# A change to a kernel

A Trainium2 kernel in Tile for eight cores. Each change is traced through the code before it is run; then its result is given, and at the end why.

## The inputs

From the reference program:

~~~python
kernel_name = 'mk_decoder_preln_d1_seqx_r4_e54141'
~~~

The reference program's inputs, by name, type and shape, before any split over the cores:

~~~text
x: bfloat16 [2, 512, 1024]
ctx_4096: bfloat16 [2, 1024, 1024]
L0_attn_Wq: bfloat16 [1024, 1024]
L0_attn_Wk: bfloat16 [1024, 256]
L0_attn_Wv: bfloat16 [1024, 256]
L0_attn_Wo: bfloat16 [1024, 1024]
L0_xattn_x1_scale: bfloat16 [1]
L0_xattn_x1_zp: bfloat16 [1]
L0_xattn_x2_scale: bfloat16 [1]
L0_xattn_x2_zp: bfloat16 [1]
L0_ffn_weight: bfloat16 [1024, 1024]
L0_ffn_bias: bfloat16 [1024]
~~~

## The kernel

This version passes the check below.

~~~python
import ml_dtypes
import numpy as np
import concourse.bass as bass
import concourse.tile as tile
from concourse import mybir
from concourse.libnrt import (
    PhysicalAddress,
    get_dma_mask_from_physical,
    logical_to_physical_core_id,
)
F32 = mybir.dt.float32
BF16 = mybir.dt.bfloat16
FP16 = mybir.dt.float16
I32 = mybir.dt.int32
I16 = mybir.dt.int16
U8 = mybir.dt.uint8
ALU = mybir.AluOpType
ACTF = mybir.ActivationFunctionType
AX = mybir.AxisListType
ENG = mybir.EngineType
T = 512
D = 1024
NT = 4
KT = 8
HD = 32
P = 128
EPS = 1e-5
CHUNKS = (256, 256, 256, 256)
PIECES = ((0, 0, 512), (1, 0, 256), (1, 256, 256))
SM_SCALE = 1.0 / float(np.sqrt(np.float32(HD)))
NORM2 = 72.0 * float(np.sqrt(HD))
def input_shard_spec():
    return {
        "x": ("core_a", None, None),
        "ctx_4096": ("core_a", ("core_b", "hbm"), None),
        "L0_attn_Wq": (None, ("core_b", "hbm")),
        "L0_attn_Wk": (None, ("core_b", "hbm")),
        "L0_attn_Wv": (None, ("core_b", "hbm")),
        "L0_ffn_weight": (("core_a", "core_b", "hbm"), None),
    }
def _rope_tables():
    inv = 1.0 / 500000.0 ** (np.arange(0, HD, 2, dtype=np.float32) / np.float32(HD))
    f = np.einsum("i,j->ij", np.arange(T, dtype=np.float32), inv.astype(np.float32))
    cos, sin = np.cos(f), np.sin(f)
    tab = np.concatenate([cos, cos, -sin, sin], axis=1).astype(np.float16)
    return np.ascontiguousarray(tab.reshape(NT, P, 2 * HD).transpose(1, 0, 2))
class _Peer:
    def __init__(self, arm):
        self.rank = arm.logical % 8
        self.base = arm.logical - self.rank
        self.node = arm.node_id_4
        self.phys = arm.pa.phys
    def to(self, r):
        ph = logical_to_physical_core_id(self.base + r, self.node, trn_type="TRN2")
        pa = PhysicalAddress.from_phys(ph)
        return pa.rid, pa.pnc, get_dma_mask_from_physical(self.phys, ph)
def _take(mask, taken, n):
    out = 0
    for e in range(16):
        if n and (mask & ~taken) >> e & 1:
            out |= 1 << e
            n -= 1
    assert n == 0
    return out
def kernel(tc: tile.TileContext, ins: dict, outs: list) -> None:
    nc = tc.nc
    x_d, c_d = ins["x"][0], ins["ctx_4096"][0]
    wq_d, wk_d, wv_d, wo_d = (ins["L0_attn_W" + s] for s in "qkvo")
    wf_d, bias_d = ins["L0_ffn_weight"], ins["L0_ffn_bias"]
    out_d = outs[0][:, :, :].rearrange("b t d -> (b t) d")
    rope_d = nc.inline_tensor(_rope_tables(), name="rope_tab")
    identh_d = nc.inline_tensor(np.eye(P, dtype=np.float16), name="identh_tab")
    identb_d = nc.inline_tensor(np.eye(P, dtype=np.float32).astype(ml_dtypes.bfloat16), name="identb_tab")
    with (
        tc.tile_pool(name="per", bufs=1) as per,
        tc.tile_pool(name="wk", bufs=2) as wk,
    ):
        x_sb = per.tile([P, NT, D], BF16, name="x_sb")
        wq = per.tile([P, KT, 256], BF16, name="wq")
        wkv = per.tile([P, 2, KT, 64], BF16, name="wkv")
        wo = per.tile([P, KT, D], BF16, name="wo")
        craw = per.tile([P, 2, D], BF16, name="craw")
        cu8 = per.tile([P, 2, D], U8, name="cu8")
        cq = per.tile([P, 4, 2, D], FP16, name="cq")
        cqu = per.tile([P, 4, 2, D], U8, name="cqu")
        nrm = per.tile([P, NT, 10], F32, name="nrm")
        wf = per.tile([P, D], BF16, name="wf")
        wfi = per.tile([P, D], I16, name="wfi")
        wfh = per.tile([P, D], FP16, name="wfh")
        wfT = per.tile([P, KT, P], FP16, name="wfT")
        wfA = per.tile([P, 8, KT, P], FP16, name="wfA")
        bias_b = per.tile([P, D], BF16, name="bias_b")
        bias_q = per.tile([P, D], I16, name="bias_q")
        xres = per.tile([P, D], BF16, name="xres")
        rope = per.tile([P, NT, 2 * HD], FP16, name="rope")
        ident_b = per.tile([P, P], BF16, name="ident_b")
        ident_h = per.tile([P, P], FP16, name="ident_h")
        sc4 = per.tile([P, 4], BF16, name="sc4")
        sc = per.tile([P, 8], F32, name="sc")
        ones_b = per.tile([P, 1], BF16, name="ones_b")
        eps_t = per.tile([P, 1], F32, name="eps_t")
        cst = per.tile([P, 2], F32, name="cst")
        vaug = per.tile([P, NT, 2, HD + 1], BF16, name="vaug")
        qkT = per.tile([P, 4, NT, P], BF16, name="qkT")
        ctxS = per.tile([P, NT, 2, P], BF16, name="ctxS")
        ctxR = per.tile([P, 4, 2, P], BF16, name="ctxR")
        x1 = per.tile([P, D], F32, name="x1")
        x2 = per.tile([P, D], F32, name="x2")
        xh = per.tile([P, D], FP16, name="xh")
        xc = per.tile([P, D], F32, name="xc")
        qT = per.tile([P, KT, P], FP16, name="qT")
        gath = [per.tile([P, 8, n], BF16, name=f"gath{i}") for i, n in enumerate(CHUNKS)]
        dum = per.tile([P, T], BF16, name="dum")
        def ld_x(t):
            nc.sync.dma_start(out=x_sb[:, t, :], in_=x_d[t * P : (t + 1) * P, :])
        ld_x(0)
        ld_x(1)
        nc.sync.dma_start(out=wq[:], in_=wq_d[:, :].rearrange("(p k) n -> p k n", p=P))
        for i, w_d in enumerate((wk_d, wv_d)):
            nc.sync.dma_start(out=wkv[:, i, :, :], in_=w_d[:, :].rearrange("(p k) n -> p k n", p=P))
        ld_x(2)
        ld_x(3)
        nc.scalar.dma_start(out=ident_b[:], in_=identb_d[:, :])
        nc.scalar.dma_start(out=ident_h[:], in_=identh_d[:, :])
        nc.scalar.dma_start(out=rope[:], in_=rope_d[:, :, :])
        for i, nm in enumerate(("x1_scale", "x1_zp", "x2_scale", "x2_zp")):
            nc.gpsimd.dma_start(
                out=sc4[:, i : i + 1], in_=ins["L0_xattn_" + nm][:].partition_broadcast(P)
            )
        nc.sync.dma_start(out=craw[:], in_=c_d.rearrange("(k p) n -> p k n", p=P))
        nc.sync.dma_start(out=wf[:], in_=wf_d[:, :])
        pid = nc.sync.partition_id()
        nc.sync.dma_start(out=xres[:], in_=x_d[bass.ds((pid & 3) * P, P), :])
        nc.sync.dma_start(out=wo[:], in_=wo_d[:, :].rearrange("(k p) n -> p k n", p=P))
        nc.sync.dma_start(out=bias_b[:], in_=bias_d[:].partition_broadcast(P))
        nc.scalar.preload_act_table_set("natural_log_exp_and_others")
        nc.vector.memset(eps_t[:], EPS)
        nc.vector.memset(cst[:, 0:1], float(np.log(256.0)))
        nc.vector.memset(cst[:, 1:2], -127.5 / 256.0)
        nc.vector.memset(dum[:], 0.0)
        nc.vector.memset(ones_b[:], 1.0)
        nc.vector.memset(vaug[:], 1.0)
        def prep_scalars():
            nc.vector.reciprocal(sc[:, 7:8], sc4[:, 0:1])
            nc.vector.reciprocal(sc[:, 2:3], sc4[:, 2:3])
            nc.gpsimd.tensor_scalar(sc[:, 1:2], sc4[:, 1:2], 1024.0, None, ALU.add)
            nc.gpsimd.tensor_copy(sc[:, 3:4], sc4[:, 3:4])
            nc.gpsimd.tensor_tensor(sc[:, 4:5], sc4[:, 0:1], sc4[:, 2:3], ALU.mult)
            nc.gpsimd.tensor_scalar(sc[:, 5:6], sc[:, 1:2], -1.0, None, ALU.mult)
            nc.gpsimd.tensor_scalar(sc[:, 6:7], sc4[:, 3:4], -1.0, None, ALU.mult)
            nc.scalar.activation(sc[:, 0:1], sc[:, 7:8], ACTF.Ln)
        def ln_stats(srcs):
            st = wk.tile([P, len(srcs), 6], F32, name="bnst", bufs=4)
            for i, s in enumerate(srcs):
                nc.vector.bn_stats(st[:, i, :], s)
            mv = wk.tile([P, 2], F32, name="mv", bufs=4)
            nc.vector.bn_aggr(mv[:], st[:])
            rs = wk.tile([P, 1], F32, name="rs", bufs=4)
            nc.scalar.activation(rs[:], mv[:, 1:2], ACTF.Ln, bias=eps_t[:])
            nc.scalar.activation(rs[:], rs[:], ACTF.Exp, scale=-0.5)
            return mv, rs
        with tc.collective(
            replica_groups=[list(range(8))],
            shared_outs=[wfA[:], ctxR[:], cqu[:]] + [g[:] for g in gath],
            sems=11,
        ) as cc:
            s_wf, s_ctx = cc.sems[0], cc.sems[1]
            s_cq = cc.sems[2]
            s_out = cc.sems[3:11]
            def tile_attention(ps):
                sq = wk.tile([P, NT, 10, HD], BF16, name="sq", bufs=1)
                raw_t = {}
                r_t, tp_t, st_t, rs_t, xn_t, xT_t, mm_t, qk_t, s_t, pt_t, pv_t, cx_t = {}, {}, {}, {}, {}, {}, {}, {}, {}, {}, {}, {}
                def warm(n):
                    wt = ps.tile([P, 384], F32, name="mm", bufs=1)
                    for _ in range(n):
                        nc.tensor.matmul(
                            wt[:], lhsT=dum[:, 0:P], rhs=dum[:, 0:384], start=True, stop=True
                        )
                def stat_a(t):
                    st_t[t] = wk.tile([P, 2, 6], F32, name="bnst", bufs=4)
                    nc.vector.bn_stats(st_t[t][:, 0, :], x_sb[:, t, 0:512])
                def stat_b(t, now=True):
                    nc.vector.bn_stats(st_t[t][:, 1, :], x_sb[:, t, 512:1024])
                    mv = wk.tile([P, 2], F32, name="mv", bufs=4)
                    nc.vector.bn_aggr(mv[:], st_t[t][:])
                    rs = wk.tile([P, 1], F32, name="rs", bufs=4)
                    rs_t[t] = mv, rs
                    if now:
                        rstd_x(t)
                def rstd_x(t):
                    mv, rs = rs_t[t]
                    nc.scalar.activation(rs[:], mv[:, 1:2], ACTF.Ln, bias=eps_t[:])
                    nc.scalar.activation(rs[:], rs[:], ACTF.Exp, scale=-0.5)
                def norm(t):
                    mv, rs = rs_t[t]
                    xn_t[t] = wk.tile([P, D], BF16, name="xn")
                    nc.vector.tensor_scalar(
                        xn_t[t][:], x_sb[:, t, :], mv[:, 0:1], rs[:], ALU.subtract, ALU.mult
                    )
                def norm_pool(t):
                    mv, rs = rs_t[t]
                    nm = wk.tile([P, 1], F32, name="nm")
                    nc.vector.tensor_scalar(nm[:], mv[:, 0:1], rs[:], -1.0, ALU.mult, ALU.mult)
                    xn_t[t] = wk.tile([P, D], BF16, name="xn")
                    nc.gpsimd.tensor_scalar(
                        xn_t[t][:], x_sb[:, t, :], rs[:], nm[:], ALU.mult, ALU.add
                    )
                def trans(t):
                    xnv = xn_t[t][:].rearrange("p (a k) -> p k a", k=KT)
                    xT_t[t] = wk.tile([P, KT, P], BF16, name="xT")
                    tp_t[t] = []
                    for k0, n in ((0, 4), (4, 4)) if t == 0 else ((0, 8),):
                        tp = ps.tile([P, n, P], BF16, name="tp", bufs=2)
                        for k in range(n):
                            nc.tensor.transpose(tp[:, k, :], xnv[:, k0 + k, :], ident_b[:])
                        tp_t[t].append((tp, k0, n))
                def trans_ev(t, *engs):
                    for (tp, k0, n), eng in zip(tp_t[t], engs):
                        eng(xT_t[t][:, k0 : k0 + n, :], tp[:])
                def qkv_q(t):
                    mm_t[t] = ps.tile([P, 384], F32, name="mm", bufs=1)
                    for k in range(KT):
                        nc.tensor.matmul(
                            mm_t[t][:, 0:256], lhsT=xT_t[t][:, k, :], rhs=wq[:, k, :],
                            start=(k == 0), stop=(k == KT - 1),
                        )
                def qkv_kv(t):
                    for k in range(KT):
                        nc.tensor.matmul(
                            mm_t[t][:, 256:384], lhsT=xT_t[t][:, k, :], rhs=wkv[:, :, k, :],
                            start=(k == 0), stop=(k == KT - 1),
                        )
                def evac(t, eng):
                    raw_t[t] = qk_t[t] = wk.tile([P, 384], BF16, name="qk", bufs=3)
                    eng(qk_t[t][:], mm_t[t][:])
                    nc.gpsimd.tensor_copy(
                        vaug[:, t, :, 0:HD], qk_t[t][:, 320:384].rearrange("p (g d) -> p g d", g=2)
                    )
                def norm_sq(t):
                    raw = raw_t[t][:, 0:320].rearrange("p (h d) -> p h d", d=HD)
                    nc.gpsimd.tensor_tensor(sq[:, t, :, :], raw, raw, ALU.mult)
                def norm_sum(t):
                    nc.vector.tensor_reduce(nrm[:, t, :], sq[:, t, :, :], AX.X, ALU.add)
                def ropes(t):
                    qk = qk_t[t][:, 0:320].rearrange("p (a b c) -> p a b c", b=2, c=16)
                    cosb = rope[:, t, 0:HD].unsqueeze(1).to_broadcast([P, 10, HD])
                    r1 = wk.tile([P, 10, HD], BF16, name="r1")
                    r2 = wk.tile([P, 10, 2, 16], BF16, name="r2")
                    nc.vector.tensor_tensor(
                        r1[:], qk.rearrange("p a b c -> p a (b c)"), cosb, ALU.mult
                    )
                    for hf in range(2):
                        sb = rope[:, t, HD + 16 * hf : HD + 16 * hf + 16]
                        sb = sb.unsqueeze(1).to_broadcast([P, 10, 16])
                        nc.vector.tensor_tensor(r2[:, :, hf, :], qk[:, :, 1 - hf, :], sb, ALU.mult)
                    qr = wk.tile([P, 4, P], BF16, name="qr")
                    r2f = r2[:].rearrange("p a b c -> p a (b c)")
                    nc.vector.tensor_tensor(
                        qr[:, 0:2, :].rearrange("p g (h d) -> p (g h) d", d=HD),
                        r1[:, 0:8, :], r2f[:, 0:8, :], ALU.add,
                    )
                    for g in range(2):
                        nc.vector.tensor_tensor(
                            qr[:, 2 + g, :].rearrange("p (h d) -> p h d", d=HD),
                            r1[:, 8 + g, :].unsqueeze(1).to_broadcast([P, 4, HD]),
                            r2f[:, 8 + g, :].unsqueeze(1).to_broadcast([P, 4, HD]),
                            ALU.add,
                        )
                    qk_t[t] = qr
                def qtrans(t):
                    tq = ps.tile([P, 4, P], BF16, name="tp", bufs=2)
                    for i in range(4):
                        nc.tensor.transpose(tq[:, i, :], qk_t[t][:, i, :], ident_b[:])
                    nc.vector.tensor_copy(qkT[:, :, t, :], tq[:])
                def scores(t, j, last=False):
                    g, hh = divmod(j, 2)
                    w = (t + 1) * P
                    s = ps.tile([P, 2, T], F32, name="s", bufs=2)
                    for i in range(t + 1):
                        for h2 in range(2):
                            r = 32 * (2 * hh + h2)
                            nc.tensor.matmul(
                                s[:, h2, i * P : (i + 1) * P],
                                lhsT=qkT[r : r + 32, 2 + g, i, :],
                                rhs=qkT[r : r + 32, g, t, :],
                                start=True, stop=True, tile_position=(r, 0),
                            )
                    pt = wk.tile([P, 2, T], BF16, name="pt", bufs=8)
                    if last:
                        nc.scalar.activation(pt[:, :, w - P : w], s[:, :, w - P : w], ACTF.Exp, scale=SM_SCALE)
                        nc.scalar.activation(pt[:, :, 0 : w - P], s[:, :, 0 : w - P], ACTF.Exp, scale=SM_SCALE)
                    else:
                        nc.scalar.activation(pt[:, :, 0:w], s[:, :, 0:w], ACTF.Exp, scale=SM_SCALE)
                    nc.gpsimd.affine_select(
                        pt[:, :, t * P : w], pt[:, :, t * P : w],
                        pattern=[[0, 2], [1, P]], compare_op=ALU.is_ge, fill=0.0,
                        base=0, channel_multiplier=-1,
                    )
                    pt_t[t, j] = pt
                def values(t, j):
                    g, hh = divmod(j, 2)
                    if j == 0:
                        pv_t[t, 0] = pv_t[t, 1] = ps.tile([P, 8, HD + 1], F32, name="pv", bufs=1)
                    if (t, j) == (NT - 1, 2):
                        pv_t[t, 1] = ps.tile([P, 8, HD + 1], F32, name="mm", bufs=1)
                    for h2 in range(2):
                        for i in range(t + 1):
                            nc.tensor.matmul(
                                pv_t[t, g][:, 2 * j + h2, :],
                                lhsT=pt_t[t, j][:, h2, i * P : (i + 1) * P],
                                rhs=vaug[:, i, g, :],
                                start=(i == 0), stop=(i == t),
                            )
                def context(t, gs=(0, 2)):
                    g0, g1 = gs
                    pv = pv_t[t, g0][:, 4 * g0 : 4 * g1, :]
                    rl = wk.tile([P, 8], F32, name="rl", bufs=3)
                    rl = rl[:, 4 * g0 : 4 * g1]
                    nc.vector.reciprocal(rl.unsqueeze(2), pv[:, :, HD : HD + 1])
                    if t not in cx_t:
                        cx_t[t] = wk.tile([P, 2, P], BF16, name="cx")
                    nc.vector.tensor_tensor(
                        cx_t[t][:, g0:g1, :].rearrange("p g (h d) -> p (g h) d", d=HD),
                        pv[:, :, 0:HD], rl.unsqueeze(2).to_broadcast([P, 4 * (g1 - g0), HD]), ALU.mult,
                    )
                def context_t(t, gs=(0, 2)):
                    g0, g1 = gs
                    tcx = ps.tile([P, 2, P], BF16, name="tp", bufs=2)
                    for g in range(g0, g1):
                        nc.tensor.transpose(tcx[:, g, :], cx_t[t][:, g, :], ident_b[:])
                    nc.vector.tensor_copy(ctxS[:, t, g0:g1, :], tcx[:, g0:g1, :])
                def in_range():
                    g1 = wk.tile([P, NT * 10], BF16, name="g1")
                    nc.vector.tensor_scalar(
                        g1[:], nrm[:].rearrange("p t h -> p (t h)"), NORM2, None, ALU.is_le
                    )
                    cnt = ps.tile([1, NT * 10], F32, name="mm", bufs=1)
                    nc.tensor.matmul(cnt[:], lhsT=ones_b[:], rhs=g1[:], start=True, stop=True)
                    return cnt
                def count(cnt):
                    ok = wk.tile([1, 1], I32, name="ok")
                    with nc.allow_low_precision("counts up to 5120"):
                        nc.vector.tensor_reduce(ok[:], cnt[:], AX.X, ALU.add)
                    return ok
                def exact_attention():
                    mask = per.tile([P, NT, T], BF16, name="mask")
                    nc.gpsimd.memset(mask[:], 0.0)
                    nc.gpsimd.affine_select(
                        mask[:], mask[:], pattern=[[P, NT], [-1, T]], compare_op=ALU.is_ge,
                        fill=-1e30, base=0, channel_multiplier=1,
                    )
                    qkf = qkT[:].rearrange("p g t q -> p (g t) q")
                    with tc.For_i(0, 2 * NT) as m:
                        g, t = (m >> 2) & 1, m & 3
                        q = wk.tile([P, 1, P], BF16, name="qx")
                        k = wk.tile([P, 1, NT, P], BF16, name="kx")
                        v = wk.tile([P, NT, 1, HD + 1], BF16, name="vx")
                        nc.vector.tensor_copy(q[:], qkf[:, bass.ds(m, 1), :])
                        nc.vector.tensor_copy(v[:], vaug[:, :, bass.ds(g, 1), :])
                        nc.vector.tensor_copy(k[:], qkT[:, bass.ds(((m >> 2) & 1) + 2, 1), :, :])
                        pv = ps.tile([P, 4, HD + 1], F32, name="pv", bufs=1)
                        for hh in range(2):
                            s = ps.tile([P, 2, T], F32, name="s", bufs=2)
                            for h2 in range(2):
                                r = 32 * (2 * hh + h2)
                                nc.tensor.matmul(
                                    s[:, h2, :], lhsT=q[r : r + 32, 0, :],
                                    rhs=k[r : r + 32, 0, :, :].rearrange("p t q -> p (t q)"),
                                    start=True, stop=True, tile_position=(r, 0),
                                )
                            sm = wk.tile([P, 2, T], F32, name="sm", bufs=1)
                            mk = mask[:, bass.ds(t, 1), :]
                            nm = wk.tile([P, 2], F32, name="nmax")
                            for h2 in range(2):
                                nc.vector.scalar_tensor_tensor(
                                    sm[:, h2, :], s[:, h2, :], SM_SCALE, mk[:, 0, :], ALU.mult, ALU.add
                                )
                            nc.vector.tensor_reduce(nm[:], sm[:], AX.X, ALU.max)
                            nc.vector.tensor_scalar(nm[:], nm[:], -1.0, None, ALU.mult)
                            pe = wk.tile([P, 2, T], BF16, name="pe", bufs=1)
                            tp = ps.tile([P, 2, NT, P], BF16, name="tp", bufs=2)
                            for h2 in range(2):
                                nc.scalar.activation(
                                    pe[:, h2, :], sm[:, h2, :], ACTF.Exp, bias=nm[:, h2 : h2 + 1]
                                )
                                for i in range(NT):
                                    nc.tensor.transpose(
                                        tp[:, h2, i, :], pe[:, h2, i * P : (i + 1) * P], ident_b[:]
                                    )
                            pT = wk.tile([P, 2, NT, P], BF16, name="pT", bufs=1)
                            nc.vector.tensor_copy(pT[:], tp[:])
                            for h2 in range(2):
                                for i in range(NT):
                                    nc.tensor.matmul(
                                        pv[:, 2 * hh + h2, :], lhsT=pT[:, h2, i, :],
                                        rhs=v[:, i, 0, :],
                                        start=(i == 0), stop=(i == NT - 1),
                                    )
                        rl = wk.tile([P, 4], F32, name="rlx")
                        nc.vector.reciprocal(rl[:].unsqueeze(2), pv[:, :, HD : HD + 1])
                        cx = wk.tile([P, 4, HD], BF16, name="cxx")
                        nc.vector.tensor_tensor(
                            cx[:], pv[:, :, 0:HD], rl[:].unsqueeze(2).to_broadcast([P, 4, HD]), ALU.mult
                        )
                        tcx = ps.tile([P, P], BF16, name="tp", bufs=2)
                        nc.tensor.transpose(tcx[:], cx[:].rearrange("p h d -> p (h d)"), ident_b[:])
                        nc.vector.tensor_copy(
                            ctxS[:, bass.ds(m & 3, 1), bass.ds(g, 1), :],
                            tcx[:].unsqueeze(1).unsqueeze(1),
                        )
                def ffn_bias():
                    nc.gpsimd.tensor_scalar(bias_q[:], bias_b[:], 256.0, 0.0, ALU.mult, ALU.add)
                def ffn_weight():
                    nc.gpsimd.tensor_scalar(wfi[:], wf[:], 256.0, 0.0, ALU.mult, ALU.add)
                    nc.gpsimd.tensor_copy(wfh[:], wfi[:])
                def ffn_weight_t():
                    tw = ps.tile([P, KT, P], FP16, name="tp", bufs=2)
                    for k in range(KT):
                        nc.tensor.transpose(tw[:, k, :], wfh[:, k * P : (k + 1) * P], ident_h[:])
                    nc.scalar.copy(wfT[:], tw[:])
                def ctx_quant(k):
                    nc.gpsimd.tensor_scalar(
                        cu8[:, k, :], craw[:, k, :], sc[:, 2:3], sc[:, 3:4], ALU.mult, ALU.add
                    )
                def ctx_conv(i, eng):
                    dst, src = cq[:, i // 2, i % 2, :], cqu[:, i // 2, i % 2, :]
                    if eng is nc.scalar:
                        eng.activation(dst, src, ACTF.Identity, bias=sc[:, 6:7])
                    else:
                        eng.tensor_scalar(dst, src, sc[:, 6:7], None, ALU.add)
                def ctx_send():
                    for arm in tc.SwitchCoreId([ENG.Pool], n=256):
                        me = _Peer(arm)
                        half = me.rank - me.rank % 4
                        taken, trs = 0, []
                        for j in range(4):
                            rid, pnc, mask = me.to(half + j)
                            m = _take(mask, taken, 4)
                            taken |= m
                            trs.append(
                                bass.RemoteDMATransfer(
                                    dma_engine_mask=m,
                                    srcs=[cu8[:].rearrange("p k n -> p (k n)")],
                                    dsts=[
                                        bass.Dst(
                                            cqu[:, me.rank % 4, :, :].rearrange("p k n -> p (k n)"),
                                            rid=rid, pnc=pnc, write_sem=s_cq.sem,
                                        )
                                    ],
                                )
                            )
                        cc.remote_dma_fused(trs)
                    cc.wait_inc(s_cq, 16, acquire=[cqu[:]])
                def sc2(t, j):
                    scores(t, j)
                    scores(t, j + 1)
                def val2(t, j):
                    values(t, j)
                    values(t, j + 1)
                act, dve = nc.scalar.copy, nc.vector.tensor_copy
                warm(12)
                stat_a(0)
                stat_b(0)
                stat_a(1)
                norm(0)
                stat_b(1)
                trans(0)
                trans_ev(0, dve, act)
                warm(3)
                qkv_q(0)
                qkv_kv(0)
                norm(1)
                prep_scalars()
                ctx_quant(0)
                stat_a(2)
                stat_b(2, False)
                evac(0, act)
                trans(1)
                trans_ev(1, act)
                rstd_x(2)
                warm(4)
                ropes(0)
                qtrans(0)
                norm(2)
                qkv_q(1)
                sc2(0, 0)
                qkv_kv(1)
                ctx_quant(1)
                ctx_send()
                stat_a(3)
                stat_b(3, False)
                evac(1, act)
                trans(2)
                trans_ev(2, act)
                sc2(0, 2)
                norm_sq(0)
                rstd_x(3)
                warm(2)
                ropes(1)
                qtrans(1)
                norm(3)
                qkv_q(2)
                sc2(1, 0)
                norm_sq(1)
                val2(0, 0)
                qkv_kv(2)
                evac(2, dve)
                val2(0, 2)
                trans(3)
                trans_ev(3, act)
                sc2(1, 2)
                ropes(2)
                qtrans(2)
                context(0)
                norm_sum(0)
                sc2(2, 0)
                norm_sq(2)
                qkv_q(3)
                qkv_kv(3)
                sc2(2, 2)
                evac(3, dve)
                val2(1, 0)
                val2(1, 2)
                ropes(3)
                qtrans(3)
                context(1)
                context_t(0)
                norm_sum(1)
                norm_sum(2)
                sc2(3, 0)
                norm_sq(3)
                norm_sum(3)
                cnt = in_range()
                ffn_weight()
                val2(2, 0)
                val2(2, 2)
                context(2)
                scores(3, 2)
                ok = count(cnt)
                context_t(1)
                values(3, 0)
                scores(3, 3, True)
                ffn_bias()
                values(3, 1)
                context_t(2)
                context(3, (0, 1))
                values(3, 2)
                context_t(3, (0, 1))
                values(3, 3)
                context(3, (1, 2))
                context_t(3, (1, 2))
                ok = nc.values_load(
                    ok[0:1, 0:1], engines=[ENG.PE, ENG.Activation, ENG.DVE, ENG.Pool, ENG.SP],
                    min_val=0, max_val=P * NT * 10,
                )
                with tc.If(ok < P * NT * 10):
                    exact_attention()
                for i, eng in enumerate((act, dve, act, dve, act, dve, act, dve)):
                    ctx_conv(i, nc.scalar if eng is act else nc.vector)
                ffn_weight_t()
                warm(4)
            with (
                tc.tile_pool(name="psA", bufs=1, space=bass.MemoryType.PSUM) as ps,
                tc.manual_schedule(engines={ENG.PE, ENG.Activation, ENG.DVE, ENG.Pool}),
            ):
                tile_attention(ps)
            for arm in tc.SwitchCoreId([ENG.Pool], n=256):
                me = _Peer(arm)
                half = me.rank - me.rank % 4
                taken, trs = 0, []
                for j in range(4):
                    rid, pnc, mask = me.to(half + j)
                    m = _take(mask, taken, 4)
                    taken |= m
                    trs.append(
                        bass.RemoteDMATransfer(
                            dma_engine_mask=m,
                            srcs=[ctxS[:, j, :, :].rearrange("p g q -> p (g q)")],
                            dsts=[
                                bass.Dst(
                                    ctxR[:, me.rank % 4, :, :].rearrange("p g q -> p (g q)"),
                                    rid=rid, pnc=pnc, write_sem=s_ctx.sem,
                                )
                            ],
                        )
                    )
                cc.remote_dma_fused(trs)
            cc.wait_inc(s_ctx, 16, acquire=[ctxR[:]])
            inc = cc.remote_dma_broadcast_einops(
                wfA[:].rearrange("p r k o -> p r (k o)"), wfT[:].rearrange("p k o -> p (k o)"),
                remote_sem=s_wf, repeat="R p f -> S p R f",
            )
            cc.wait_inc(s_wf, inc, acquire=[wfA[:]])
            def warm(n):
                for _ in range(n):
                    nc.tensor.matmul(wtile[:], lhsT=dum[:, 0:P], rhs=dum[:], start=True, stop=True)
            def pipeline(items, *stages):
                for i in range(max(n for n, _ in stages) + len(items)):
                    for n, stage in stages:
                        if 0 <= i - n < len(items):
                            stage(*items[i - n])
            def rstd(st, bias):
                mv = wk.tile([P, 2], F32, name="mv", bufs=4)
                nc.vector.bn_aggr(mv[:], st[:])
                rs = wk.tile([P, 1], F32, name="rs", bufs=4)
                nc.scalar.activation(rs[:], mv[:, 1:2], ACTF.Ln, bias=eps_t[:])
                nc.scalar.activation(rs[:], rs[:], ACTF.Exp, scale=-0.5, bias=bias)
                return mv, rs
            with (
                tc.tile_pool(name="psB", bufs=1, space=bass.MemoryType.PSUM, reuse_waits="tile") as ps,
                tc.manual_schedule(engines={ENG.PE, ENG.Activation, ENG.DVE}),
            ):
                wtile = ps.tile([P, T], F32, name="wt", bufs=1)
                a = [ps.tile([P, T], F32, name="acc", bufs=5) for _ in PIECES]
                st = wk.tile([P, len(PIECES), 6], F32, name="bnst2", bufs=2)
                for i, (n, c0, w) in enumerate(PIECES):
                    nc.tensor.matmul(
                        a[i][:, 0:w], lhsT=ident_b[:],
                        rhs=xres[:, n * T + c0 : n * T + c0 + w], start=True, stop=False,
                    )
                    for k in range(KT):
                        nc.tensor.matmul(
                            a[i][:, 0:w], lhsT=ctxR[:, k // 2, k % 2, :],
                            rhs=wo[:, k, n * T + c0 : n * T + c0 + w],
                            start=False, stop=(k == KT - 1),
                        )
                    nc.vector.bn_stats(st[:, i, :], a[i][:, 0:w])
                    if i < 2:
                        nc.scalar.copy(x1[:, n * T + c0 : n * T + c0 + w], a[i][:, 0:w])
                warm(6)
                mv, rs = rstd(st, sc[:, 0:1])
                nc.scalar.copy(x1[:, n * T + c0 : n * T + c0 + w], a[i][:, 0:w])
                b = [ps.tile([P, T], F32, name="acc", bufs=5) for _ in PIECES]
                tq2 = ps.tile([P, KT, P], FP16, name="tp", bufs=2)
                kk = ((0, 2), (2, 5), (5, 8))
                def center2(k0, k1):
                    cs = slice(k0 * P, k1 * P)
                    nc.vector.tensor_scalar(xc[:, cs], x1[:, cs], mv[:, 0:1], None, ALU.subtract)
                def quant2(k0, k1):
                    cs = slice(k0 * P, k1 * P)
                    nc.vector.tensor_scalar(xh[:, cs], xc[:, cs], rs[:], sc[:, 1:2], ALU.mult, ALU.add)
                def clip2(k0, k1):
                    cs = slice(k0 * P, k1 * P)
                    nc.vector.tensor_scalar(xh[:, cs], xh[:, cs], 1024.0, 1279.0, ALU.max, ALU.min)
                    for k in range(k0, k1):
                        nc.tensor.transpose(tq2[:, k, :], xh[:, k * P : (k + 1) * P], ident_h[:])
                    nc.scalar.activation(
                        qT[:, k0:k1, :], tq2[:, k0:k1, :], ACTF.Identity, bias=sc[:, 5:6]
                    )
                def mm2(k0, k1):
                    for k in range(k0, k1):
                        nc.tensor.matmul(
                            b[0][:], lhsT=qT[:, k, :], rhs=cq[:, k // 2, k % 2, 0:T],
                            start=(k == 0), stop=(k == KT - 1),
                        )
                pipeline(kk, (0, center2), (1, quant2), (1, clip2), (2, mm2))
                st = wk.tile([P, len(PIECES), 6], F32, name="bnst2", bufs=2)
                for i, (n, c0, w) in enumerate(PIECES):
                    cs = slice(n * T + c0, n * T + c0 + w)
                    for k in range(KT):
                        if i:
                            nc.tensor.matmul(
                                b[i][:, 0:w], lhsT=qT[:, k, :], rhs=cq[:, k // 2, k % 2, cs],
                                start=(k == 0), stop=(k == KT - 1),
                            )
                    nc.vector.scalar_tensor_tensor(
                        x2[:, cs], b[i][:, 0:w], sc[:, 4:5], x1[:, cs], ALU.mult, ALU.add
                    )
                    nc.vector.bn_stats(st[:, i, :], x2[:, cs])
                warm(6)
                mv, rs = rstd(st, cst[:, 0:1])
                xi = per.tile([P, D], I16, name="xi")
                xT3 = per.tile([P, KT, P], FP16, name="xT3")
                tq3 = ps.tile([P, KT, P], FP16, name="tp", bufs=2)
                f = [ps.tile([P, T], F32, name="acc", bufs=5) for _ in CHUNKS]
                def ffn(c, k):
                    o0 = sum(CHUNKS[:c])
                    nc.tensor.matmul(
                        f[c][:, 0 : CHUNKS[c]], lhsT=xT3[:, k, :],
                        rhs=wfA[:, o0 // P : (o0 + CHUNKS[c]) // P, k, :],
                        start=(k == 0), stop=(k == KT - 1),
                    )
                def center3(k0, k1):
                    cs = slice(k0 * P, k1 * P)
                    nc.vector.tensor_scalar(xc[:, cs], x2[:, cs], mv[:, 0:1], None, ALU.subtract)
                def quant3(k0, k1):
                    cs = slice(k0 * P, k1 * P)
                    nc.vector.tensor_scalar(xi[:, cs], xc[:, cs], rs[:], None, ALU.mult)
                def clip3(k0, k1):
                    cs = slice(k0 * P, k1 * P)
                    nc.vector.tensor_copy(xh[:, cs], xi[:, cs])
                    for k in range(k0, k1):
                        nc.tensor.transpose(tq3[:, k, :], xh[:, k * P : (k + 1) * P], ident_h[:])
                    nc.scalar.copy(xT3[:, k0:k1, :], tq3[:, k0:k1, :])
                def mm3(k0, k1):
                    for k in range(k0, k1):
                        ffn(0, k)
                pipeline(kk, (0, center3), (1, quant3), (1, clip3), (2, mm3))
                for c, w in enumerate(CHUNKS):
                    o0 = sum(CHUNKS[:c])
                    cs = slice(o0, o0 + w)
                    if c:
                        for k in range(KT):
                            ffn(c, k)
                    o1 = wk.tile([P, w], I16, name=f"o1{w}")
                    nc.scalar.activation(
                        o1[:], f[c][:, 0:w], ACTF.Identity,
                        bias=cst[:, 1:2], scale=1.0 / 256.0,
                    )
                    o2 = wk.tile([P, w], I16, name=f"o2{w}")
                    nc.vector.tensor_tensor(o2[:], o1[:], bias_q[:, cs], ALU.add)
                    nc.vector.scalar_tensor_tensor(
                        gath[c][:, 0, :], o2[:], 1.0 / 256.0, x2[:, cs], ALU.mult, ALU.add
                    )
            for arm in tc.SwitchCoreId([ENG.Pool, ENG.SP], n=256):
                me = _Peer(arm)
                for c, w in enumerate(CHUNKS):
                    o0 = sum(CHUNKS[:c])
                    if me.rank:
                        rid, pnc, mask = me.to(0)
                        cc.remote_dma(
                            gath[c][:, me.rank, :], gath[c][:, 0, :],
                            remote_sem=s_out[2 * c + me.rank // 4],
                            pid=pnc, routing_id=rid, dma_engine_mask=_take(mask, 0, 8),
                        )
                    else:
                        for h in range(2):
                            cc.wait_inc(
                                s_out[2 * c + h], 8 * (3 + h), acquire=[gath[c][:, 4 * h : 4 * h + 4, :]]
                            )
                            nc.sync.dma_start(
                                out=out_d[h * T : (h + 1) * T, o0 : o0 + w].rearrange(
                                    "(r p) n -> p r n", p=P
                                ),
                                in_=gath[c][:, 4 * h : 4 * h + 4, :],
                            )
~~~

## The check

Each version is built for the chip and then run in the instruction-level simulator with its race detector on. The run must end, and the outputs must be finite and agree with the reference within bounds. A version can fail by a data race, a semaphore race, a deadlock, NaN or inf, wrong values, a read of memory that it has not written, or a refusal by the build. The simulator fills memory that was never written with NaN and refuses most reads of bytes that still belong to an earlier tile. Tile gives a tile its slot at its first write; tiles of one tag take their slots in the order in which the code first writes them, while other ready work may be reordered; a deadlock over slots is found when the kernel is built.

## Change 1, to the kernel above

~~~diff
--- before.py
+++ after.py
@@ -200,11 +200,9 @@
                     )
                 def norm_pool(t):
                     mv, rs = rs_t[t]
-                    nm = wk.tile([P, 1], F32, name="nm")
-                    nc.vector.tensor_scalar(nm[:], mv[:, 0:1], rs[:], -1.0, ALU.mult, ALU.mult)
                     xn_t[t] = wk.tile([P, D], BF16, name="xn")
                     nc.gpsimd.tensor_scalar(
-                        xn_t[t][:], x_sb[:, t, :], rs[:], nm[:], ALU.mult, ALU.add
+                        xn_t[t][:], x_sb[:, t, :], mv[:, 0:1], rs[:], ALU.subtract, ALU.mult
                     )
                 def trans(t):
                     xnv = xn_t[t][:].rearrange("p (a k) -> p k a", k=KT)
@@ -218,9 +216,10 @@
                 def trans_ev(t, *engs):
                     for (tp, k0, n), eng in zip(tp_t[t], engs):
                         eng(xT_t[t][:, k0 : k0 + n, :], tp[:])
-                def qkv_q(t):
-                    mm_t[t] = ps.tile([P, 384], F32, name="mm", bufs=1)
-                    for k in range(KT):
+                def qkv_q(t, k0=0, k1=KT):
+                    if k0 == 0:
+                        mm_t[t] = ps.tile([P, 384], F32, name="mm", bufs=1)
+                    for k in range(k0, k1):
                         nc.tensor.matmul(
                             mm_t[t][:, 0:256], lhsT=xT_t[t][:, k, :], rhs=wq[:, k, :],
                             start=(k == 0), stop=(k == KT - 1),
@@ -239,7 +238,7 @@
                     )
                 def norm_sq(t):
                     raw = raw_t[t][:, 0:320].rearrange("p (h d) -> p h d", d=HD)
-                    nc.gpsimd.tensor_tensor(sq[:, t, :, :], raw, raw, ALU.mult)
+                    nc.vector.tensor_tensor(sq[:, t, :, :], raw, raw, ALU.mult)
                 def norm_sum(t):
                     nc.vector.tensor_reduce(nrm[:, t, :], sq[:, t, :, :], AX.X, ALU.add)
                 def ropes(t):
@@ -254,24 +253,19 @@
                         sb = rope[:, t, HD + 16 * hf : HD + 16 * hf + 16]
                         sb = sb.unsqueeze(1).to_broadcast([P, 10, 16])
                         nc.vector.tensor_tensor(r2[:, :, hf, :], qk[:, :, 1 - hf, :], sb, ALU.mult)
-                    qr = wk.tile([P, 4, P], BF16, name="qr")
-                    r2f = r2[:].rearrange("p a b c -> p a (b c)")
+                    qr = wk.tile([P, 10, HD], BF16, name="qr")
                     nc.vector.tensor_tensor(
-                        qr[:, 0:2, :].rearrange("p g (h d) -> p (g h) d", d=HD),
-                        r1[:, 0:8, :], r2f[:, 0:8, :], ALU.add,
-                    )
-                    for g in range(2):
-                        nc.vector.tensor_tensor(
-                            qr[:, 2 + g, :].rearrange("p (h d) -> p h d", d=HD),
-                            r1[:, 8 + g, :].unsqueeze(1).to_broadcast([P, 4, HD]),
-                            r2f[:, 8 + g, :].unsqueeze(1).to_broadcast([P, 4, HD]),
-                            ALU.add,
-                        )
+                        qr[:], r1[:], r2[:].rearrange("p a b c -> p a (b c)"), ALU.add
+                    )
                     qk_t[t] = qr
                 def qtrans(t):
                     tq = ps.tile([P, 4, P], BF16, name="tp", bufs=2)
                     for i in range(4):
-                        nc.tensor.transpose(tq[:, i, :], qk_t[t][:, i, :], ident_b[:])
+                        if i < 2:
+                            src = qk_t[t][:, 4 * i : 4 * i + 4, :]
+                        else:
+                            src = qk_t[t][:, 6 + i, :].unsqueeze(1).to_broadcast([P, 4, HD])
+                        nc.tensor.transpose(tq[:, i, :], src, ident_b[:])
                     nc.vector.tensor_copy(qkT[:, :, t, :], tq[:])
                 def scores(t, j, last=False):
                     g, hh = divmod(j, 2)
@@ -452,9 +446,9 @@
                             )
                         cc.remote_dma_fused(trs)
                     cc.wait_inc(s_cq, 16, acquire=[cqu[:]])
-                def sc2(t, j):
+                def sc2(t, j, last=False):
                     scores(t, j)
-                    scores(t, j + 1)
+                    scores(t, j + 1, last)
                 def val2(t, j):
                     values(t, j)
                     values(t, j + 1)
@@ -472,77 +466,76 @@
                 qkv_kv(0)
                 norm(1)
                 prep_scalars()
-                ctx_quant(0)
                 stat_a(2)
                 stat_b(2, False)
                 evac(0, act)
+                rstd_x(2)
                 trans(1)
                 trans_ev(1, act)
-                rstd_x(2)
-                warm(4)
+                norm_pool(2)
+                warm(3)
                 ropes(0)
                 qtrans(0)
-                norm(2)
-                qkv_q(1)
+                qkv_q(1, 0, 4)
                 sc2(0, 0)
-                qkv_kv(1)
-                ctx_quant(1)
-                ctx_send()
+                qkv_q(1, 4, 8)
                 stat_a(3)
                 stat_b(3, False)
+                ctx_quant(0)
+                sc2(0, 2)
+                qkv_kv(1)
                 evac(1, act)
+                rstd_x(3)
                 trans(2)
                 trans_ev(2, act)
-                sc2(0, 2)
-                norm_sq(0)
-                rstd_x(3)
-                warm(2)
+                norm_pool(3)
                 ropes(1)
                 qtrans(1)
-                norm(3)
-                qkv_q(2)
+                norm_sq(0)
+                norm_sum(0)
+                qkv_q(2, 0, 4)
                 sc2(1, 0)
-                norm_sq(1)
                 val2(0, 0)
+                qkv_q(2, 4, 8)
                 qkv_kv(2)
-                evac(2, dve)
+                evac(2, act)
                 val2(0, 2)
                 trans(3)
+                sc2(1, 2)
                 trans_ev(3, act)
-                sc2(1, 2)
                 ropes(2)
                 qtrans(2)
                 context(0)
-                norm_sum(0)
+                norm_sq(1)
+                norm_sum(1)
                 sc2(2, 0)
-                norm_sq(2)
+                ctx_quant(1)
+                ctx_send()
                 qkv_q(3)
                 qkv_kv(3)
+                evac(3, act)
                 sc2(2, 2)
-                evac(3, dve)
                 val2(1, 0)
                 val2(1, 2)
                 ropes(3)
                 qtrans(3)
                 context(1)
                 context_t(0)
-                norm_sum(1)
+                norm_sq(3)
+                norm_sum(3)
+                norm_sq(2)
                 norm_sum(2)
                 sc2(3, 0)
-                norm_sq(3)
-                norm_sum(3)
+                val2(2, 0)
                 cnt = in_range()
-                ffn_weight()
-                val2(2, 0)
                 val2(2, 2)
                 context(2)
-                scores(3, 2)
+                sc2(3, 2, True)
                 ok = count(cnt)
                 context_t(1)
                 values(3, 0)
-                scores(3, 3, True)
-                ffn_bias()
                 values(3, 1)
+                ffn_weight()
                 context_t(2)
                 context(3, (0, 1))
                 values(3, 2)
@@ -556,6 +549,7 @@
                 )
                 with tc.If(ok < P * NT * 10):
                     exact_attention()
+                ffn_bias()
                 for i, eng in enumerate((act, dve, act, dve, act, dve, act, dve)):
                     ctx_conv(i, nc.scalar if eng is act else nc.vector)
                 ffn_weight_t()
~~~

### Trace

1. Hunks in order.
- `norm_pool`: drops tile `nm`; Pool now computes (x − mean)·rstd from `mv[:, 0:1]` and `rs[:]`.
- `qkv_q(t, k0, k1)`: the accumulation over k may be split; tag `mm`.
- `norm_sq`: moves from Pool to DVE; `sq`, `raw_t`.
- `ropes`/`qtrans`: `qr` becomes [P, 10, 32]; the fourfold copy of each K head moves into a stride-0 transpose input; tag `tp`.
- `sc2(t, j, last)`: passes `last` to the second `scores`.
- Main sequence: reordered; `norm(2)`/`norm(3)` become `norm_pool`; `evac(2)`/`evac(3)` go to ACT; `ctx_quant`, `ctx_send`, `ffn_weight` and `ffn_bias` come later; some warms shrink.

2. `norm_pool`. Are `mv` and `rs` written first? `stat_b(2, False)` fills `rs_t[2]` and writes `mv`; `rstd_x(2)` follows, then `norm_pool(2)`. For t=3 the order is `stat_b(3, False)`, `rstd_x(3)`, `norm_pool(3)`. All operands are SBUF, so Pool's lack of PSUM access does not matter. The two pointer scalars are both F32. Value: subtract then mult, as in `norm`. Tag `xn` has two slots: tile 2 takes tile 0's after `trans(0)`, tile 3 takes tile 1's after `trans(1)`. Both transposes are written earlier on PE and need the DVE norms, none of Pool's. `nm` has no other reader.

3. Split `qkv_q`. Trips for t=1: k=0..3 with start at k=0, then `sc2(0, 0)`, then k=4..7 with stop at 7, then `sc2(0, 2)`, then `qkv_kv(1)`. Does anything clear has_written in the `mm` bank mid-group? Scores write tag `s`, in other banks. The PSUM budget is s 2×2 banks + mm 1 + pv 1 + tp 2 = 8. For t=2, `sc2(1, 0)` and `val2(0, 0)` intervene and write s and pv only. `qkv_kv`'s start clears the bits of the whole bank, but only after the q columns are complete, and the Trainium skill's PSUM page says that the clear leaves data alone. `mm_t[t]` is allocated only when k0 == 0, so the second call finds the same tile.

4. `mm` slot order: warm(12), warm(3), mm0, warm(3), mm1, mm2, mm3, cnt, pv(3,1). mm0 is released by `evac(0, act)`, written before warm(3). mm1 is released by `evac(1, act)`, before `qkv_q(2, 0, 4)`; mm2 by `evac(2, act)`; mm3 by `evac(3, act)`, before `in_range`. cnt is released by `count(cnt)`, written before `values(3, 2)`. No tile waits for a release written after it.

5. ACT against PE. Could `evac(1, act)` be stuck? ACT holds exp(0,0..3), then evac(1). PE holds scores(0,2), scores(0,3), then kv(1). The s slots for (0,2) and (0,3) come free after exp(0,0) and exp(0,1). `trans_ev(3, act)` now follows `sc2(1, 2)`; PE runs `trans(3)` before those scores. `trans(3)` needs the tp slot of `trans(2)`, freed by the earlier `trans_ev(2, act)`, and xn3 from Pool. `norm_pool(3)` precedes the affine_selects of (1,0), and needs nothing beyond `rstd_x(3)` and `trans(1)`. The chain always points backwards.

6. Remaining tp order: trans2, qtrans1, trans3, qtrans2, qtrans3, context_t(0), context_t(1), and so on. qtrans2 reuses qtrans1's slot, freed by its DVE copy. qtrans3 takes trans3's, freed by `trans_ev(3, act)`, written before `qtrans(2)`. xT3 takes xT1's slot once `qkv_kv(1)` is done, long earlier.

7. `pt`, 8 slots. Tiles 1–8 are t=0 and t=1. (2,0),(2,1) need (0,0),(0,1) released: `val2(0, 0)` precedes. (2,2),(2,3) need `val2(0, 2)`: precedes. (3,0),(3,1) need `val2(1, 0)`, and (3,2),(3,3) need `val2(1, 2)`: both precede `sc2(3, 0)`. `sc2(3, 2, True)` gives last only to j=3, as before.

8. `pv`, one slot. `context(0)` is before `val2(1, 0)`, `context(1)` before `val2(2, 0)`, `context(2)` before `values(3, 0)`. DVE reaches `context(2)` through g1 of `in_range`; PE's cnt matmul sits between `val2(2, 0)` and `val2(2, 2)` and needs g1, which needs only nrm. `cx` has two slots: `context(2)` follows `context_t(0)`, and `context(3, (0, 1))` follows `context_t(1)`.

9. `qk`, three slots. `evac(3)` takes qk0's slot, whose readers are the vaug copy, `ropes(0)` and `norm_sq(0)`, all written earlier. qk1 and qk2 are not displaced, so the late `norm_sq(2)` reads live bytes through `raw_t[2]`, although `qk_t[2]` was rebound.

10. `norm_sq`/`norm_sum`. Every t appears: 0, 1, 3, 2, each square before its sum, all before `in_range`. So all 40 columns of nrm are written. The two SBUF inputs are the same AP, so they share a quadrant.

11. `ropes`/`qtrans` indices. `qr` row h holds head h: 0..7 queries, 8 and 9 keys. i=0 takes rows 0..3, i=1 rows 4..7, i=2 row 8, i=3 row 9. The broadcast [P, 4, 32] gives 128 columns with the key repeated at 0, 32, 64, 96, exactly the old `qr[:, 2 + g, :]`. qkT therefore has the same contents.

12. Is a three-dim transpose input legal? The output is [128, 128] and the input's free extent is 4·32 = 128, contraction P = 128. The SBUF page gives an operand one start address with step/count pairs in up to four dims; partitions come from dim 0, and the later steps 0 and 1 stay in the row. `wkv[:, :, k, :]` shows a multi-dim moving operand, but no printed passing line uses a multi-dim or stride-0 stationary one. The Trainium skill does not say that the builder's transpose accepts a shape of rank 3; the hardware form allows it. This remains the open risk.

13. `ctx_quant`/`ctx_send`. `sc[:, 2:3]` and `sc[:, 3:4]` come from `prep_scalars`, earlier. Both halves of cu8 are written on Pool before the send. Each core sends to the four cores of its half, itself included, before its `cc.wait_inc(s_cq, 16, acquire=[cqu[:]])`, and no send needs a peer's data, so there is no cross-core cycle. Counts are unchanged at 4 senders × 4 engines = 16. `ctx_conv` still follows.

14. `ffn_weight` precedes `ffn_weight_t`. `ffn_bias` now follows the `If`, still before the psB reads of bias_q, a tracked tile. `exact_attention` reads qkT and vaug, whose layouts are unchanged, and shares no new tag. SBUF shrinks, since qr falls from 1024 to 640 bytes per slot.

15. Weighing. Every slot chain points to an earlier release, the values are algebraically the same, and all reads have writers. The riskiest new access is the stride-0 `src` of `nc.tensor.transpose(tq[:, i, :], src, ident_b[:])`. Its 128 columns match the output and stay within the row, which closes it as far as the printed lines go; a refusal over rank is the residual doubt. The forecast is a pass.

Verdict before the run: it passes the check (chance of passing: 80 in 100).

### Result

The version was refused by the build.

~~~text
AssertionError: matmul: the stationary operand (lhsT) lowers to [[320, 128], [0, 4], [1, 32]], which must be a [K, M] pattern with exactly one free dimension (got 3 dims including the partition dim); slice or rearrange lhsT so its free dims merge (the compiler back end: "RHS AP can only have one free dimension")
~~~

## Trying a fix

Step 12 left this open and step 15 closed it wrongly. The message describes the stationary operand of `nc.tensor.transpose(tq[:, i, :], src, ident_b[:])`. Its row step 320 is 10·32, the row of `qr`. The pair [0, 4] is the `to_broadcast([P, 4, HD])` taken at i = 2 or 3, and [1, 32] is one head. Step 0 cannot merge with a run of 32 at step 1, so two free dims remain where one is allowed. The query slices have steps 32 and 1 over 4 and 32 elements, which merge into [1, 128]. The change set this off by moving the key copy from `ropes` into `src`. A repair can supply 128 contiguous columns per key head. A copy after the merged add does so and keeps the ten-head add.

~~~diff
--- before.py
+++ after.py
@@ -258,12 +258,19 @@
                         qr[:], r1[:], r2[:].rearrange("p a b c -> p a (b c)"), ALU.add
                     )
-                    qk_t[t] = qr
+                    kr = wk.tile([P, 2, P], BF16, name="kr")
+                    for g in range(2):
+                        nc.vector.tensor_copy(
+                            kr[:, g, :].rearrange("p (h d) -> p h d", d=HD),
+                            qr[:, 8 + g, :].unsqueeze(1).to_broadcast([P, 4, HD]),
+                        )
+                    qk_t[t] = qr, kr
                 def qtrans(t):
+                    qr, kr = qk_t[t]
                     tq = ps.tile([P, 4, P], BF16, name="tp", bufs=2)
                     for i in range(4):
                         if i < 2:
-                            src = qk_t[t][:, 4 * i : 4 * i + 4, :]
+                            src = qr[:, 4 * i : 4 * i + 4, :].rearrange("p h d -> p (h d)")
                         else:
-                            src = qk_t[t][:, 6 + i, :].unsqueeze(1).to_broadcast([P, 4, HD])
+                            src = kr[:, i - 2, :]
                         nc.tensor.transpose(tq[:, i, :], src, ident_b[:])
                     nc.vector.tensor_copy(qkT[:, :, t, :], tq[:])
~~~

Each transpose now takes a [128, 128] operand with one free dim, and the BF16 copies repeat each key head at columns 0, 32, 64 and 96, so `qkT` is unchanged. The new tag `kr` costs 512 bytes in each of two slots; `qtrans` of the tile two earlier, written before, releases a slot. The space is small. The remaining risk is a second fault in the reordered sequence that the refusal hid. Chance of passing: 84 in 100.

The patched version passed the check.

The run confirms that the patched version builds and passes the check; it was not run on a chip. The patch cures the fault for the check, since each `src` now has one free dim. The ten-head add stays, but the fourfold key copy is back on DVE as two `tensor_copy` calls per tile, so that part of the change is given up. No run tested the query `rearrange` alone.

## Why change 1 failed

DoubleRow aside, the stationary operand of a matmul must lower to the partition dim plus exactly one free dim; the build's message states this rule for `lhsT`. The rule reaches `nc.tensor.transpose` because a transpose passes its data as that operand, which the message's `lhsT` shows and the Trainium skill's TensorE page supports.

Before the change, DVE wrote the four key copies into `qr[:, 2 + g, :]`, so each transpose read 128 adjacent columns.

On a chip. The build refuses this version, so no program exists and nothing reaches a chip.

The trace in hindsight. Step 12 reached the right operand and left it as the open risk, but it held that "the hardware form allows it". It took the SBUF page's general operand layout of up to four dims as enough for the stationary operand, although its own multi-dim example, `wkv[:, :, k, :]`, is, as it said itself, a moving operand. It also put the doubt on rank, when what counts is whether the free dims merge.

The printed code gave the warning. Step 12 itself noted that no passing line has a multi-dim or stride-0 stationary operand. `xnv[:, k0 + k, :]`, `qkT[r : r + 32, 2 + g, i, :]` and the old `qk_t[t][:, i, :]` each lower to one free dim, and the old `ropes` wrote out the fourfold copy on DVE. Step 15 then called the access closed because its 128 columns match the output and stay within the row; neither fact counts its free dims.

Step 4's list of `mm` tiles leaves out the closing `warm(4)`. That tile follows pv(3,1), whose last reader `context(3, (1, 2))` is written earlier, so the conclusion of step 4 holds. The patched version passed with the reordered sequence unchanged, so no second fault was hidden behind the refusal for the check.

To carry over. When a change feeds a broadcast or multi-dim view to `nc.tensor.transpose` or to a matmul as `lhsT`, write out its steps and counts and check that the free dims merge into one. A stride-0 repeat of a run longer than one element does not merge.
